# A change to a kernel

A Trainium2 kernel in Tile for eight cores. Each change is traced through the code before it is run; then its result is given, and at the end why.

## The inputs

From the reference program:

~~~python
kernel_name = 'mk_adaln_d1_jaxref_r4_396dff'
~~~

The reference program's inputs, by name, type and shape, before any split over the cores:

~~~text
L0_attn_x: bfloat16 [4, 1024, 256]
L0_attn_Wq: bfloat16 [256, 256]
L0_attn_bq: bfloat16 [256]
L0_attn_Wk: bfloat16 [256, 256]
L0_attn_bk: bfloat16 [256]
L0_attn_Wv: bfloat16 [256, 256]
L0_attn_bv: bfloat16 [256]
L0_attn_Wo: bfloat16 [256, 256]
L0_attn_bo: bfloat16 [256]
L0_ffn_wf: bfloat16 [256, 256]
L0_ffn_uf: bfloat16 [256, 256]
L0_ffn_bf: bfloat16 [256]
L0_ffn_wi: bfloat16 [256, 256]
L0_ffn_ui: bfloat16 [256, 256]
L0_ffn_bi: bfloat16 [256]
L0_ffn_wc: bfloat16 [256, 256]
L0_ffn_uc: bfloat16 [256, 256]
L0_ffn_bc: bfloat16 [256]
L0_ffn_wo: bfloat16 [256, 256]
L0_ffn_uo: bfloat16 [256, 256]
L0_ffn_bo: bfloat16 [256]
L0_ffn_in_c: bfloat16 [256]
L0_c: bfloat16 [4, 256]
L0_wmod: bfloat16 [256, 1536]
~~~

## The kernel

This version passes the check below. Lines that stand in the diff are not repeated here, as marked.

~~~python
from concourse import mybir
import concourse.bass as bass
from concourse.masks import make_identity
F32 = mybir.dt.float32
BF = mybir.dt.bfloat16
ACT = mybir.ActivationFunctionType
ALU = mybir.AluOpType
AX = mybir.AxisListType
ET = mybir.EngineType
# ... lines 10 to 15 stand in the diff
        "L0_attn_x": (ab, None, None),
        "L0_c": (ab, None),
        "L0_attn_Wq": ("hbm", None),
        "L0_attn_Wk": ("hbm", None),
        "L0_attn_Wv": ("hbm", None),
        "L0_attn_bq": ("hbm",),
        "L0_attn_bv": ("hbm",),
    }
def flat(ap):
    n = len(ap.shape)
    names = " ".join("abcdef"[: n - 1])
    return ap.rearrange(f"p {names} -> p ({names})")
def kernel(tc, ins, outs):
    nc = tc.nc
    with (
        tc.sbuf_pool(name="const", bufs=1) as cp,
        tc.sbuf_pool(name="stage", bufs=2) as stp,
        tc.sbuf_pool(name="probs", bufs=4) as pp,
        tc.sbuf_pool(name="ph2", bufs=2) as p2,
        tc.psum_pool(name="psS", bufs=2) as psS,
# ... lines 36 to 43 stand in the diff
    xt = cp.tile([128, 8, 256], BF, name="xt")
    c_row = cp.tile([1, 256], BF, name="c_row")
    wmod = cp.tile([128, 2, 1536], BF, name="wmod")
    wmod_d = ins["L0_wmod"].rearrange("(k p) f -> p k f", p=128)
    wraw = {nm: cp.tile([128, 256], BF, name=f"{nm}_raw") for nm in ("Wk", "Wq", "Wv")}
    bq_row = cp.tile([1, 2, 4, 32], BF, name="bq_row")
# ... lines 50 to 61 stand in the diff
    nc.sync.dma_start(
# ... lines 63 to 68 stand in the diff
    nc.sync.dma_start(out=xs2[:], in_=x_d[0, :, :].rearrange("(i s p) f -> p i s f", i=2, s=8))
# ... lines 70 to 77 stand in the diff
        nc.sync.dma_start(out=w[:], in_=ins["L0_ffn_" + nm].rearrange("(c p) f -> p c f", p=128))
# ... lines 79 to 94 stand in the diff
    nc.vector.memset(kmask[:], 0.0)
    for j in range(4):
        nc.vector.memset(selmask[32 * j : 32 * j + 16, 32 * j + 16 : 32 * j + 17], -SHIFT)
        nc.vector.memset(kmask[32 * j : 32 * j + 32, j : j + 1], 1.0)
# ... lines 99 to 161 stand in the diff
    for nm in ("Wk", "Wq"):
        pt = psW.tile([128, 2, 128], BF, name="w")
        for d in range(2):
            nc.tensor.transpose(pt[:, d, :], wraw[nm][:, 128 * d : 128 * d + 128], ident[:])
# ... lines 166 to 175 stand in the diff
            nc.tensor.matmul(ps[:, g : g + 1], lhsT=awk[:, g, d].rearrange("p j i -> p (j i)"), rhs=ones[:, 0:1], start=(d == 0), stop=(d == 1))
# ... lines 177 to 216 stand in the diff
        nc.vector.tensor_scalar(kZ[h][:, sl], kX[g][:, sl], kmask[:, j : j + 1], None, op0=ALU.mult)
# ... lines 218 to 227 stand in the diff
        nc.vector.tensor_scalar(qX[g][:, sl], pq[:], bqc[:, g : g + 1], 0.25, op0=ALU.add, op1=ALU.mult)
# ... lines 229 to 238 stand in the diff
        for t in range(4):
            kt = 4 * half + t
            for d in range(2):
                nc.tensor.matmul(pv[:, t, :], lhsT=hT[d][:, 128 * kt : 128 * kt + 128], rhs=wvT[:, d, :], start=False, stop=(t == 3 and d == 1), skip_group_check=True)
        nc.vector.tensor_copy(
            vaug[:, 4 * half : 4 * half + 4, :, 0:16].rearrange("p t h i -> p (t h) i"),
            pv[:].rearrange("p t (h i) -> p (t h) i", i=16),
# ... lines 246 to 265 stand in the diff
        S = St[u] = psS.tile([128, 2, 512], F32, name="S")
        for hh in range(2):
            h = 2 * pr + hh
            nc.tensor.matmul(S[:, hh, :], lhsT=kZ[h][:, 128 * kt : 128 * kt + 128], rhs=qX[h // 4][:, 512 * qb : 512 * qb + 512], start=True, stop=True)
# ... lines 270 to 281 stand in the diff
                    acc[:, hh, qt, :], lhsT=P[:, hh, 128 * qt : 128 * qt + 128], rhs=vaug[:, kt, 2 * pr + hh, :],
                    start=(kt == 0 and hh == 0 and qt == 0), stop=(kt == 7 and hh == 1 and qt == 3), skip_group_check=True,
                )
        if kt == 7:
            if pr == 0:
                atn[qb] = p2.tile([128, 4, 128], BF, name="atn")
            r = rall[:, qb, pr]
            nc.vector.reciprocal(r, acc[:, :, :, 16])
            for hh in range(2):
                h = 2 * pr + hh
                nc.vector.tensor_tensor(
                    atn[qb][:, :, 16 * h : 16 * h + 16], acc[:, hh, :, 0:16],
                    r[:, hh, :].unsqueeze(2).broadcast_to([128, 4, 16]), op=ALU.mult,
                )
    def send_att(qb):
        pt = psW.tile([128, 4, 128], BF, name="w")
        for qt in range(4):
            nc.tensor.transpose(pt[:, qt, :], atn[qb][:, qt, :], ident[:])
        attT = p2.tile([128, 512], BF, name="attT")
        nc.vector.tensor_copy(attT[:], flat(pt[:]))
        dst = attZ[qb][:, 64:1088].rearrange("p (r c) -> p r c", c=128)[:, :, 0:64]
        with tc.collective(replica_groups=GROUPS, shared_outs=[dst], sems=1) as cc:
            (sem,) = cc.sems
            inc = cc.remote_dma_broadcast_einops(
# ... lines 306 to 329 stand in the diff
                k_mask(h, lh)
            yield
        yield from q_proj(0, 1, psW, "w")
# ... lines 333 to 338 stand in the diff
                for o in range(2):
                    nc.tensor.transpose(pt[:, i, o, :], raw[:, o, 128 * i : 128 * i + 128], ident[:])
                if i == 0:
                    yield
            w = cp.tile([128, 2, 256], BF, name=f"{nm}_T")
# ... lines 344 to 349 stand in the diff
        W2["brow"] = brow
        yield
# ... lines 352 to 358 stand in the diff
        e0 = cp.tile([128, 2, 64], BF, name="e0")
        nc.vector.tensor_scalar(e0[:], ps[:, 0:2].unsqueeze(2).broadcast_to([128, 2, 64]), 2.0, None, op0=ALU.mult)
        W2["e0"] = e0
        modB = cp.tile([128, 4, 4], F32, name="modB")
        nc.vector.tensor_copy(flat(modB[:])[:, 0:8], ps[:, 8:16])
# ... lines 364 to 409 stand in the diff
        rs = p2.tile([128, 2], F32, name="rs2")
        x1 = p2.tile([128, 2, 256], F32, name="x1")
# ... lines 412 to 419 stand in the diff
                for hf in range(2):
                    R = 4 * b2 + 2 * bb + hf
                    o = 128 * R if bb else 128 * R + 64
                    nc.tensor.matmul(ps[:, b2, :], lhsT=az[:, o : o + 128], rhs=W2["wob"][:, 2 * b2 + bb, hf, :], start=False, stop=(b2 == 1 and bb == 1 and hf == 1), skip_group_check=True)
            yield
        for b2 in range(2):
            nc.vector.bn_stats(st[:, b2, :], ps[:, b2, :])
        for b2 in range(2):
            nc.vector.bn_aggr(mv[:, b2, :], st[:, b2, :])
        nc.vector.tensor_scalar(rs[:], mv[:, :, 1], EPS, None, op0=ALU.add)
        nc.gpsimd.tensor_tensor(rs[:], rs[:], mhalf[:, 0:2], op=ALU.pow)
        nc.vector.tensor_copy(x1[:], ps[:])
        yield
        yield
        for b2 in range(2):
            nc.vector.tensor_scalar(x1n[:, b2, :], ps[:, b2, :], mv[:, b2, 0:1], rs[:, b2 : b2 + 1], op0=ALU.subtract, op1=ALU.mult)
        yield
        h2 = p2.tile([128, 2, 2, 128], BF, name="h2")
        pt = psW.tile([128, 2, 2, 128], BF, name="w")
        for b2 in range(2):
            for i in range(2):
                nc.tensor.transpose(pt[:, b2, i, :], x1n[:, b2, 128 * i : 128 * i + 128], ident[:])
        for b in range(4):
            for i in range(2):
                sl = slice(64 * (b % 2), 64 * (b % 2) + 64)
                nc.vector.tensor_scalar(
                    h2[:, b // 2, i, sl], pt[:, b // 2, i, sl], W2["modB"][:, 2 + i, b : b + 1], W2["modB"][:, i, b : b + 1],
                    op0=ALU.mult, op1=ALU.add,
                )
        yield
        e = W2["e0"]
        Gs = {}
        def g_x(b):
            G = Gs[b] = psW.tile([128, 3, 2, 64], F32, name="w")
            first = True
            for n, nm in enumerate(("i", "c", "f")):
                for o in range(2):
                    osl = slice(128 * o, 128 * o + 128)
                    nc.tensor.matmul(G[:, n, o, :], lhsT=W2["brow"][:, n, osl], rhs=ones[:, 0:64], start=first, stop=False, skip_group_check=True)
                    first = False
                    for i in range(2):
                        nc.tensor.matmul(G[:, n, o, :], lhsT=W2["w" + nm][:, i, osl], rhs=h2[:, b // 2, i, 64 * (b % 2) : 64 * (b % 2) + 64], start=False, stop=False, skip_group_check=True)
                if n == 0:
                    yield
        yield from g_x(0)
        yield
        for b in range(4):
            G = Gs[b]
            for n, nm in enumerate(("i", "c", "f")):
                for o in range(2):
                    for i in range(2):
                        nc.tensor.matmul(G[:, n, o, :], lhsT=W2["u" + nm][:, i, 128 * o : 128 * o + 128], rhs=e[:, i, :], start=False, stop=(n == 2 and o == 1 and i == 1), skip_group_check=True)
            yield
            if b < 3:
                yield from g_x(b + 1)
            T = p2.tile([128, 3, 2, 64], F32, name="T")
            nc.scalar.activation(T[:, 0:2], G[:, 0:2], ACT.Tanh)
            nc.scalar.activation(T[:, 2], G[:, 2], ACT.Tanh)
            u1 = p2.tile([128, 2, 64], F32, name="u1")
            u2 = p2.tile([128, 2, 64], F32, name="u2")
            nc.vector.scalar_tensor_tensor(u1[:], T[:, 0], 1.0, T[:, 1], op0=ALU.add, op1=ALU.mult)
            nc.vector.scalar_tensor_tensor(u2[:], T[:, 2], 1.0, e[:], op0=ALU.add, op1=ALU.mult)
            if b < 3:
                en = p2.tile([128, 2, 64], BF, name="en")
                nc.vector.scalar_tensor_tensor(en[:], u2[:], 0.5, u1[:], op0=ALU.mult, op1=ALU.add)
            else:
                en = p2.tile([128, 2, 2, 64], BF, name="en2")
                for bb in range(2):
                    nc.vector.scalar_tensor_tensor(en[:, :, bb], u2[:], 0.5, u1[:], op0=ALU.mult, op1=ALU.add)
            e = en
            yield
            yield
        H = psW.tile([128, 2, 256], F32, name="w")
        nc.tensor.matmul(H[:], lhsT=ones[:], rhs=frow[:, 3:4, :].broadcast_to([128, 2, 256]), start=True, stop=False, skip_group_check=True)
        for b2 in range(2):
            for i in range(2):
                nc.tensor.matmul(H[:, b2, :], lhsT=h2[:, b2, i, :], rhs=W2["wo"][:, i, :], start=False, stop=False, skip_group_check=True)
        yield
# ... lines 498 to 545 stand in the diff
~~~

## The check

Each version is built for the chip and then run in the instruction-level simulator with its race detector on. The run must end, and the outputs must be finite and agree with the reference within bounds. A version can fail by a data race, a semaphore race, a deadlock, NaN or inf, wrong values, a read of memory that it has not written, or a refusal by the build. The simulator fills memory that was never written with NaN and refuses most reads of bytes that still belong to an earlier tile. Tile gives a tile its slot at its first write; tiles of one tag take their slots in the order in which the code first writes them, while other ready work may be reordered; a deadlock over slots is found when the kernel is built.

## Change 1, to the kernel above

~~~diff
--- before.py
+++ after.py
@@ -10,6 +10,8 @@
 GROUPS = [list(range(8))]
 EPS = 1e-5
 SHIFT = 1.7 / 12.8
+R_MIN, R_MAX = 1e-30, 1e28
+ENGS = {ET.PE, ET.Activation, ET.DVE, ET.SP}
 def input_shard_spec():
     ab = ("core_a", "core_b")
     return {
@@ -36,8 +38,11 @@
         tc.psum_pool(name="psA", bufs=2) as psA,
         tc.psum_pool(name="psW", bufs=2) as psW,
     ):
-        with tc.manual_schedule(engines={ET.PE, ET.Activation, ET.DVE, ET.SP}):
-            body(tc, nc, ins, outs[0], cp, stp, pp, p2, psS, psA, psW)
+        with tc.manual_schedule(engines=ENGS):
+            miss, repeat = body(tc, nc, ins, outs[0], cp, stp, pp, p2, psS, psA, psW)
+        redo = nc.values_load(miss[0:1, 0:1], min_val=0, max_val=1)
+        with tc.If(redo > 0):
+            repeat()
 def body(tc, nc, ins, out, cp, stp, pp, p2, psS, psA, psW):
     x_d = ins["L0_attn_x"]
     row = lambda nm: ins[nm].rearrange("(o f) -> o f", o=1)
@@ -50,12 +55,11 @@
     bvp = cp.tile([128, 128], BF, name="bvp")
     nc.vector.memset(bq_row[:], 0.0)
     nc.vector.memset(bvp[:], 0.0)
+    def load_x(t, n):
+        nc.sync.dma_start(out=xt[:, t : t + n, :], in_=x_d[0, 128 * t : 128 * (t + n), :].rearrange("(t p) f -> p t f", p=128))
+    load_x(0, 2)
     nc.scalar.dma_start(out=c_row[:], in_=ins["L0_c"][:, :])
-    for q in range(2):
-        nc.sync.dma_start(
-            out=xt[:, 4 * q : 4 * q + 4, :],
-            in_=x_d[0, 512 * q : 512 * q + 512, :].rearrange("(t p) f -> p t f", p=128),
-        )
+    load_x(2, 2)
     nc.scalar.dma_start(out=wmod[:, :, 0:512], in_=wmod_d[:, :, 0:512])
     nc.sync.dma_start(out=wraw["Wk"][:], in_=ins["L0_attn_Wk"][:, :])
     nc.sync.dma_start(out=wraw["Wq"][:], in_=ins["L0_attn_Wq"][:, :])
@@ -63,6 +67,7 @@
         out=bq_row[:, :, :, 0:16],
         in_=ins["L0_attn_bq"].rearrange("(o g j i) -> o g j i", o=1, g=2, j=4),
     )
+    load_x(4, 4)
     nc.sync.dma_start(out=wraw["Wv"][:], in_=ins["L0_attn_Wv"][:, :])
     nc.sync.dma_start(out=bvp[0:1, :], in_=row("L0_attn_bv"))
     xs2 = cp.tile([64, 2, 8, 256], BF, name="xs2")
@@ -70,8 +75,8 @@
     nc.sync.dma_start(out=wmod[:, :, 512:1536], in_=wmod_d[:, :, 512:1536])
     wo_a = cp.tile([128, 2, 256], BF, name="wo_a")
     nc.sync.dma_start(out=wo_a[:], in_=ins["L0_attn_Wo"].rearrange("(c p) f -> p c f", p=128))
-    bo4 = cp.tile([4, 256], BF, name="bo4")
-    nc.sync.dma_start(out=bo4[:], in_=row("L0_attn_bo").broadcast_to([4, 256]))
+    boB = cp.tile([128, 256], BF, name="boB")
+    nc.sync.dma_start(out=boB[:], in_=row("L0_attn_bo").broadcast_to([128, 256]))
     wf_raw = {}
     for nm in ("wi", "wc", "wf", "wo", "ui", "uc", "uf", "uo"):
         w = cp.tile([128, 2, 256], BF, name=f"{nm}_raw")
@@ -79,16 +84,14 @@
         wf_raw[nm] = w
     frow = cp.tile([128, 4, 256], BF, name="frow")
     inc_row = cp.tile([1, 256], BF, name="inc_row")
-    nc.gpsimd.memset(frow[:], 0.0)
-    for n, nm in enumerate(("bi", "bc", "bf", "bo")):
-        nc.sync.dma_start(out=frow[0:1, n, :], in_=row("L0_ffn_" + nm))
-    nc.sync.dma_start(out=inc_row[:], in_=row("L0_ffn_in_c"))
     ident = cp.tile([128, 128], BF, name="ident")
     make_identity(nc, ident[:])
-    mhalf = cp.tile([128, 4], F32, name="mhalf")
+    mhalf = cp.tile([128, 8], F32, name="mhalf")
     nc.gpsimd.memset(mhalf[:], -0.5)
     ones = cp.tile([128, 128], BF, name="ones")
     nc.vector.memset(ones[:], 1.0)
+    wz = cp.tile([128, 512], BF, name="wz")
+    nc.vector.memset(wz[:], 0.0)
     selmask = cp.tile([128, 128], BF, name="selmask")
     nc.vector.memset(selmask[:], 0.0)
     kmask = cp.tile([128, 4], F32, name="kmask")
@@ -99,63 +102,57 @@
     wT = {nm: cp.tile([128, 2, 2, 4, 32], BF, name=f"{nm}T") for nm in ("Wk", "Wq")}
     nc.vector.memset(wT["Wk"][:], 0.0)
     nc.vector.memset(wT["Wq"][:], 0.0)
-    vaug = cp.tile([128, 8, 8, 17], BF, name="vaug")
-    nc.gpsimd.memset(vaug[:, :, :, 16:17], 1.0)
-    attZ = [cp.tile([128, 1088], BF, name=f"attZ{i}") for i in range(2)]
-    for a in attZ:
-        nc.gpsimd.memset(a[:], 0.0)
     th = cp.tile([1, 256], F32, name="th")
     nc.scalar.activation(th[:], c_row[:], ACT.Tanh, scale=0.5)
+    sil = cp.tile([1, 256], BF, name="sil")
     hc = cp.tile([1, 256], F32, name="hc")
-    nc.vector.tensor_scalar(hc[:], c_row[:], 0.5, None, op0=ALU.mult)
-    sil = cp.tile([1, 256], BF, name="sil")
+    nc.scalar.activation(hc[:], c_row[:], ACT.Copy, scale=0.5)
     nc.vector.scalar_tensor_tensor(sil[:], th[:], 1.0, hc[:], op0=ALU.add, op1=ALU.mult)
     krow = cp.tile([128, 1], F32, name="krow")
     nc.vector.reduce_sum(krow[:], ident[:, 16:128:32], axis=AX.X)
-    ps = psW.tile([128, 512], F32, name="w")
+    xn = cp.tile([128, 8, 256], BF, name="xn")
+    hT = [cp.tile([128, 1024], BF, name=f"hT{d}") for d in range(2)]
+    st = cp.tile([128, 8, 6], F32, name="st")
+    mv = cp.tile([128, 8, 2], F32, name="mv")
+    rs = [cp.tile([128, 1], F32, name=f"rs{t}") for t in range(8)]
+    modA = cp.tile([128, 4], F32, name="modA")
+    def ln_stats(t):
+        nc.vector.bn_stats(st[:, t, :], xt[:, t, :])
+        nc.vector.bn_aggr(mv[:, t, :], st[:, t, :])
+        nc.gpsimd.tensor_scalar(rs[t][:], mv[:, t, 1:2], EPS, -0.5, op0=ALU.add, op1=ALU.pow)
+    def ln_apply(t):
+        nc.vector.tensor_scalar(xn[:, t, :], xt[:, t, :], mv[:, t, 0:1], rs[t][:], op0=ALU.subtract, op1=ALU.mult)
+    def h_transpose(hb, d, pool, tag, act=False):
+        pt = pool.tile([128, 4, 128], BF, name=tag)
+        for t in range(4):
+            nc.tensor.transpose(pt[:, t, :], xn[:, 4 * hb + t, 128 * d : 128 * d + 128], ident[:])
+        dst = hT[d][:, 512 * hb : 512 * hb + 512]
+        if act:
+            nc.scalar.activation(dst, flat(pt[:]), ACT.Identity, scale=modA[:, 2 + d : 3 + d], bias=modA[:, d : d + 1])
+        else:
+            nc.vector.tensor_scalar(dst, flat(pt[:]), modA[:, 2 + d : 3 + d], modA[:, d : d + 1], op0=ALU.mult, op1=ALU.add)
+    def warm(n):
+        ps = psW.tile([128, 512], F32, name="w")
+        for _ in range(n):
+            nc.tensor.matmul(ps[:], lhsT=ones[:], rhs=wz[:], start=True, stop=True)
+    warm(6)
+    ps = psA.tile([128, 512], F32, name="acc")
     for k in range(2):
         nc.tensor.matmul(ps[:, k : k + 1], lhsT=sil[0:1, 128 * k : 128 * k + 128], rhs=ones[0:1, 0:1], start=True, stop=True)
     scT = cp.tile([128, 2], BF, name="scT")
-    nc.vector.tensor_copy(scT[:], ps[:, 0:2])
-    scs = cp.tile([128, 8, 2], BF, name="scs")
-    scall = cp.tile([128, 8, 2], BF, name="scall")
-    xn = cp.tile([128, 8, 256], BF, name="xn")
-    hT = [cp.tile([128, 1024], BF, name=f"hT{d}") for d in range(2)]
-    lnt = []
-    def ln_stats(hb):
-        st = stp.tile([128, 4, 6], F32, name="st")
-        mv = stp.tile([128, 4, 2], F32, name="mv")
-        rs = stp.tile([128, 4], F32, name="rs")
-        for t in range(4):
-            nc.vector.bn_stats(st[:, t, :], xt[:, 4 * hb + t, :])
-        for t in range(4):
-            nc.vector.bn_aggr(mv[:, t, :], st[:, t, :])
-        nc.vector.tensor_scalar(rs[:], mv[:, :, 1], EPS, None, op0=ALU.add)
-        nc.gpsimd.tensor_tensor(rs[:], rs[:], mhalf[:], op=ALU.pow)
-        lnt.append((mv, rs))
-    def ln_apply(hb):
-        mv, rs = lnt[hb]
-        for t in range(4):
-            nc.vector.tensor_scalar(
-                xn[:, 4 * hb + t, :], xt[:, 4 * hb + t, :], mv[:, t, 0:1], rs[:, t : t + 1],
-                op0=ALU.subtract, op1=ALU.mult,
-            )
-    def h_transpose(hb):
-        for d in range(2):
-            pt = psA.tile([128, 4, 128], BF, name="acc")
-            for t in range(4):
-                nc.tensor.transpose(pt[:, t, :], xn[:, 4 * hb + t, 128 * d : 128 * d + 128], ident[:])
-            dst = hT[d][:, 512 * hb : 512 * hb + 512]
-            if d == 0:
-                nc.scalar.activation(dst, flat(pt[:]), ACT.Identity, scale=modA[:, 2:3], bias=modA[:, 0:1])
-            else:
-                nc.vector.tensor_scalar(dst, flat(pt[:]), modA[:, 3:4], modA[:, 1:2], op0=ALU.mult, op1=ALU.add)
+    nc.scalar.activation(scT[:], ps[:, 0:2], ACT.Copy)
+    warm(3)
     ln_stats(0)
-    ps = psW.tile([128, 512], F32, name="w")
+    ln_stats(1)
+    ln_stats(2)
+    ln_apply(0)
+    ln_stats(3)
+    for t in range(1, 4):
+        ln_apply(t)
+    ps = psA.tile([128, 512], F32, name="acc")
     for m in range(4):
         for k in range(2):
             nc.tensor.matmul(ps[:, m : m + 1], lhsT=wmod[:, k, 128 * m : 128 * m + 128], rhs=scT[:, k : k + 1], start=(k == 0), stop=(k == 1))
-    modA = cp.tile([128, 4], F32, name="modA")
     nc.scalar.activation(modA[:, 0:2], ps[:, 0:2], ACT.Copy)
     nc.scalar.activation(modA[:, 2:4], ps[:, 2:4], ACT.Copy, bias=1.0)
     awk = cp.tile([128, 2, 2, 4, 32], BF, name="awk")
@@ -166,10 +163,10 @@
         src = pt[:].rearrange("p d (g j i) -> p g d j i", g=2, j=4)
         for d in range(2):
             nc.scalar.activation(wT[nm][:, :, d, :, 0:16], src[:, :, d], ACT.Copy)
-    ln_apply(0)
-    ln_stats(1)
-    h_transpose(0)
     nc.scalar.activation(awk[:], wT["Wk"][:], ACT.Abs)
+    warm(3)
+    h_transpose(0, 0, psA, "acc", act=True)
+    h_transpose(0, 1, psA, "acc")
     ps = psW.tile([128, 512], F32, name="w")
     for g in range(2):
         for d in range(2):
@@ -177,40 +174,30 @@
     for g in range(2):
         nc.tensor.matmul(ps[:, 2 + g : 3 + g], lhsT=bq_row[0:1, g].rearrange("o j i -> o (j i)"), rhs=ones[0:1, 0:1], start=True, stop=True)
     kb = cp.tile([128, 4], F32, name="kb")
-    nc.scalar.activation(kb[:], ps[:, 0:4], ACT.Copy)
+    nc.vector.tensor_copy(kb[:], ps[:, 0:4])
     bqc = kb[:, 2:4]
     sel = cp.tile([128, 2, 128], BF, name="sel")
-    ln_apply(1)
     for g in range(2):
         nc.vector.tensor_scalar(sel[:, g, :], selmask[:], kb[:, g : g + 1], None, op0=ALU.mult)
-    h_transpose(1)
-    nc.vector.tensor_copy(scs[:], scT[:].unsqueeze(1).broadcast_to([128, 8, 2]))
-    xr = cp.tile([64, 2, 8, 256], BF, name="xr")
-    xrow = cp.tile([128, 2, 2, 256], BF, name="xrow")
-    with tc.collective(replica_groups=GROUPS, shared_outs=[xr[:], scall[:]], sems=1) as cc:
-        (sem,) = cc.sems
-        inc = cc.remote_dma_broadcast_einops(scall[:], scs[:], remote_sem=sem, rearrange="R p S f -> S p R f")
-        for i in range(2):
-            inc += cc.remote_dma_broadcast_einops(xr[:, i], xs2[:, i], remote_sem=sem, rearrange="R p S f -> S p R f")
-        cc.wait_inc(sem, inc, acquire=[xr[:], scall[:]])
-    xr_v = xr[:].rearrange("p i (b bb h) f -> bb h p i b f", b=2, bb=2)
-    for bb in range(2):
-        for i in range(2):
-            nc.sync.dma_start(out=xrow[64 * bb : 64 * bb + 64, i], in_=xr_v[bb, 0][:, i])
+    warm(3)
     kX = [cp.tile([128, 1024], BF, name=f"kX{g}") for g in range(2)]
     qX = [cp.tile([128, 1024], BF, name=f"qX{g}") for g in range(2)]
     kZ = [cp.tile([128, 1024], BF, name=f"kZ{h}") for h in range(8)]
+    km1 = cp.tile([128, 4], F32, name="km1")
+    nc.gpsimd.tensor_tensor(km1[:], kmask[:], krow[:].broadcast_to([128, 4]), op=ALU.mult)
+    vaug = cp.tile([128, 8, 8, 17], BF, name="vaug")
+    nc.gpsimd.memset(vaug[:, :, :, 16:17], 1.0)
+    attZ = [cp.tile([128, 1088], BF, name=f"attZ{i}") for i in range(2)]
+    rowmask = cp.tile([128, 1], F32, name="rowmask")
     def wcol(nm, g, d):
         return wT[nm][:, g, d].rearrange("p j i -> p (j i)")
-    def k_proj(g, lh, pool, tag, act=False):
+    def k_proj(g, lh, pool, tag):
         pk = pool.tile([128, 512], F32, name=tag)
         for d in range(2):
             nc.tensor.matmul(pk[:], lhsT=wcol("Wk", g, d), rhs=hT[d][:, 512 * lh : 512 * lh + 512], start=(d == 0), stop=(d == 1))
-        dst = kX[g][:, 512 * lh : 512 * lh + 512]
-        if act:
-            nc.scalar.activation(dst, pk[:], ACT.Identity, bias=krow[:])
-        else:
-            nc.vector.tensor_scalar(dst, pk[:], krow[:], None, op0=ALU.add)
+        return pk
+    def k_evac(g, lh, pk):
+        nc.vector.tensor_scalar(kX[g][:, 512 * lh : 512 * lh + 512], pk[:], krow[:], None, op0=ALU.add)
     def k_mask(h, lh):
         g, j = h // 4, h % 4
         sl = slice(512 * lh, 512 * lh + 512)
@@ -218,10 +205,10 @@
     def q_proj(g, qb, pool, tag):
         pq = pool.tile([128, 512], F32, name=tag)
         sl = slice(512 * qb, 512 * qb + 512)
-        aq = stp.tile([128, 512], BF, name="aq")
         for d in range(2):
             nc.tensor.matmul(pq[:], lhsT=wcol("Wq", g, d), rhs=hT[d][:, sl], start=(d == 0), stop=(d == 1))
         yield
+        aq = stp.tile([128, 512], BF, name="aq")
         nc.scalar.activation(aq[:], pq[:], ACT.Abs, bias=bqc[:, g : g + 1])
         yield
         nc.tensor.matmul(pq[:], lhsT=sel[:, g, :], rhs=aq[:], start=False, stop=True, skip_group_check=True)
@@ -229,10 +216,10 @@
         yield
     wvT = cp.tile([128, 2, 128], BF, name="wvT")
     def v_weights():
-        pt = psA.tile([128, 2, 128], BF, name="acc")
+        pt = psW.tile([128, 2, 128], BF, name="w")
         for d in range(2):
             nc.tensor.transpose(pt[:, d, :], wraw["Wv"][:, 128 * d : 128 * d + 128], ident[:])
-        nc.vector.tensor_copy(wvT[:], pt[:])
+        nc.scalar.activation(wvT[:], pt[:], ACT.Copy)
     def v_proj(half, pool, tag):
         pv = pool.tile([128, 4, 128], F32, name=tag)
         nc.tensor.matmul(pv[:], lhsT=ones[:], rhs=bvp[:].unsqueeze(1).broadcast_to([128, 4, 128]), start=True, stop=False, skip_group_check=True)
@@ -246,20 +233,20 @@
         )
         if half == 0:
             nc.vector.tensor_scalar(vaug[0:1, 0, :, 0:16], vaug[0:1, 0, :, 0:16], 0.5, None, op0=ALU.mult)
-    k_proj(0, 0, psW, "w", act=True)
     qg = q_proj(0, 0, psW, "w")
     next(qg)
-    k_mask(0, 0)
-    k_mask(1, 0)
+    pk = k_proj(0, 0, psW, "w")
     next(qg)
+    def k_direct(h):
+        nc.vector.tensor_scalar(kZ[h][:, 0:512], pk[:], kmask[:, h : h + 1], km1[:, h : h + 1], op0=ALU.mult, op1=ALU.add)
+    k_direct(0)
     next(qg)
-    v_weights()
+    k_direct(1)
     rall = cp.tile([128, 2, 4, 2, 4], F32, name="rall")
-    units = [(qb, pr, kt) for qb in range(2) for pr in range(4) for kt in range(8)]
     St, Pt = {}, {}
     atn = {}
     accs = {}
-    def emit_S(u):
+    def emit_S(units, u):
         if u >= len(units):
             return
         qb, pr, kt = units[u]
@@ -270,12 +257,12 @@
     def emit_exp(u):
         P = Pt[u] = pp.tile([128, 2, 512], BF, name="P")
         nc.scalar.activation(P[:], St.pop(u)[:], ACT.Exp)
-    def emit_AV(u):
+    def emit_AV(units, u):
         qb, pr, kt = units[u]
         P = Pt.pop(u)
         if kt == 0:
-            accs[0] = psA.tile([128, 2, 4, 17], F32, name="acc")
-        acc = accs[0]
+            accs[pr] = psA.tile([128, 2, 4, 17], F32, name="acc")
+        acc = accs[pr]
         for hh in range(2):
             for qt in range(4):
                 nc.tensor.matmul(
@@ -306,24 +293,55 @@
                 dst, attT[:].rearrange("p (s l) -> p s l", s=8), remote_sem=sem, rearrange="R p S f -> S p R f",
             )
             cc.wait_inc(sem, inc, acquire=[dst])
+    scs = cp.tile([128, 8, 2], BF, name="scs")
+    scall = cp.tile([128, 8, 2], BF, name="scall")
+    nc.gpsimd.tensor_copy(scs[:], scT[:].unsqueeze(1).broadcast_to([128, 8, 2]))
+    xr = cp.tile([64, 2, 8, 256], BF, name="xr")
+    xrow = cp.tile([128, 2, 2, 256], BF, name="xrow")
+    with tc.collective(replica_groups=GROUPS, shared_outs=[xr[:], scall[:]], sems=1) as cc:
+        (sem,) = cc.sems
+        inc = cc.remote_dma_broadcast_einops(scall[:], scs[:], remote_sem=sem, rearrange="R p S f -> S p R f")
+        for i in range(2):
+            inc += cc.remote_dma_broadcast_einops(xr[:, i], xs2[:, i], remote_sem=sem, rearrange="R p S f -> S p R f")
+        cc.wait_inc(sem, inc, acquire=[xr[:], scall[:]])
+    for a in attZ:
+        nc.gpsimd.memset(a[:], 0.0)
+    nc.gpsimd.memset(frow[:], 0.0)
+    for n, nm in enumerate(("bi", "bc", "bf", "bo")):
+        nc.sync.dma_start(out=frow[0:1, n, :], in_=row("L0_ffn_" + nm))
+    nc.sync.dma_start(out=inc_row[:], in_=row("L0_ffn_in_c"))
+    xr_v = xr[:].rearrange("p i (b bb h) f -> bb h p i b f", b=2, bb=2)
+    for bb in range(2):
+        for i in range(2):
+            nc.sync.dma_start(out=xrow[64 * bb : 64 * bb + 64, i], in_=xr_v[bb, 0][:, i])
     W2 = {}
     def projections_rest():
-        k_proj(0, 1, psW, "w")
-        k_mask(0, 1)
-        k_mask(1, 1)
-        yield
+        v_weights()
         v_proj(0, psW, "w")
         yield
+        k_direct(2)
+        k_direct(3)
+        for t in range(4, 8):
+            ln_stats(t)
+        yield
+        for t in range(4, 8):
+            ln_apply(t)
+        yield
+        for d in range(2):
+            h_transpose(1, d, psW, "w")
+        yield
+        yield
+        p = k_proj(0, 1, psW, "w")
+        k_evac(0, 1, p)
+        for h in range(4):
+            k_mask(h, 1)
+        yield
         v_proj(1, psW, "w")
         yield
-        for h in (2, 3):
-            for lh in range(2):
-                k_mask(h, lh)
-        yield
-        k_proj(1, 0, psW, "w")
-        yield
-        k_proj(1, 1, psW, "w")
-        yield
+        for lh in range(2):
+            p = k_proj(1, lh, psW, "w")
+            k_evac(1, lh, p)
+            yield
         yield from q_proj(1, 0, psW, "w")
         for h in range(4, 8):
             for lh in range(2):
@@ -333,6 +351,42 @@
         yield from q_proj(1, 1, psW, "w")
     def prep():
         scale = {"wi": 0.5, "wf": 0.5, "wc": 1.0, "wo": 1.0, "ui": 0.25, "uf": 0.25, "uc": 0.5, "uo": 0.5}
+        def clamp(dst, src, tmp):
+            sg, ab = tmp
+            nc.gpsimd.tensor_scalar(sg, src, 0.0, -0.5, op0=ALU.is_ge, op1=ALU.add)
+            nc.gpsimd.tensor_tensor(ab, src, sg, op=ALU.mult)
+            nc.gpsimd.tensor_scalar(ab, ab, 4.0, 0.5, op0=ALU.mult, op1=ALU.max)
+            nc.gpsimd.tensor_tensor(dst, ab, sg, op=ALU.mult)
+        sc4b = cp.tile([128, 2, 4, 64], BF, name="sc4b")
+        sc4 = scall[:, 0::2, :]
+        nc.vector.tensor_copy(sc4b[:], sc4.rearrange("p b k -> p k b").unsqueeze(3).broadcast_to([128, 2, 4, 64]))
+        gF = cp.tile([128, 6, 256], F32, name="gF")
+        tA = cp.tile([128, 6, 256], F32, name="tA")
+        tB = cp.tile([128, 6, 256], F32, name="tB")
+        gaB = cp.tile([128, 4, 256], BF, name="gaB")
+        gbB = cp.tile([128, 2, 256], BF, name="gbB")
+        for n in range(2):
+            ps = psW.tile([128, 2, 256], F32, name="w")
+            for m in range(2):
+                for k in range(2):
+                    nc.tensor.matmul(
+                        ps[:, m, :], lhsT=scall[:, 2 * (2 * n + m), k : k + 1].broadcast_to([128, 128]),
+                        rhs=wmod[:, k, 512:768], start=(k == 0), stop=(k == 1),
+                    )
+            nc.vector.tensor_copy(gF[:, 2 * n : 2 * n + 2, :], ps[:])
+            yield
+        ps = psW.tile([128, 2, 256], F32, name="w")
+        for b2 in range(2):
+            for k in range(2):
+                nc.tensor.matmul(
+                    ps[:, b2, :], lhsT=sc4b[:, k, 2 * b2 : 2 * b2 + 2, :].rearrange("p b l -> p (b l)"),
+                    rhs=wmod[:, k, 1280:1536], start=(k == 0), stop=(k == 1),
+                )
+        nc.vector.tensor_copy(gF[:, 4:6, :], ps[:])
+        clamp(gaB[:], gF[:, 0:4, :], (tA[:, 0:4, :], tB[:, 0:4, :]))
+        clamp(gbB[:], gF[:, 4:6, :], (tA[:, 4:6, :], tB[:, 4:6, :]))
+        W2["gbB"] = gbB
+        yield
         for nm, raw in [("Wo", wo_a)] + list(wf_raw.items()):
             pt = psW.tile([128, 2, 2, 128], BF, name="w")
             for i in range(2):
@@ -344,6 +398,15 @@
             nc.vector.tensor_scalar(flat(w[:]), flat(pt[:]), scale.get(nm, 1.0), None, op0=ALU.mult)
             W2[nm] = w
             yield
+            if nm == "Wo":
+                wob = cp.tile([128, 4, 2, 256], BF, name="wob")
+                bogaB = cp.tile([128, 2, 256], BF, name="bogaB")
+                for b in range(4):
+                    nc.gpsimd.tensor_tensor(wob[:, b], w[:], gaB[:, b : b + 1, :].broadcast_to([128, 2, 256]), op=ALU.mult)
+                for bb in range(2):
+                    sl = slice(64 * bb, 64 * bb + 64)
+                    nc.gpsimd.tensor_tensor(bogaB[sl], boB[sl].unsqueeze(1).broadcast_to([64, 2, 256]), gaB[sl, bb::2, :], op=ALU.mult)
+                W2["wob"], W2["bogaB"] = wob, bogaB
         brow = cp.tile([128, 3, 256], BF, name="brow")
         nc.vector.tensor_scalar(brow[:, 0::2, :], frow[:, 0:3:2, :], 0.5, None, op0=ALU.mult)
         nc.vector.tensor_copy(brow[:, 1, :], frow[:, 1, :])
@@ -352,7 +415,6 @@
         ps = psW.tile([128, 512], F32, name="w")
         for k in range(2):
             nc.tensor.matmul(ps[:, k : k + 1], lhsT=inc_row[0:1, 128 * k : 128 * k + 128], rhs=ones[0:1, 0:1], start=True, stop=True)
-        sc4 = scall[:, 0::2, :]
         for m in range(4):
             for k in range(2):
                 nc.tensor.matmul(ps[:, 8 + 4 * m : 12 + 4 * m], lhsT=wmod[:, k, 768 + 128 * m : 896 + 128 * m], rhs=sc4[:, :, k], start=(k == 0), stop=(k == 1))
@@ -364,46 +426,7 @@
         nc.vector.tensor_scalar(flat(modB[:])[:, 8:16], ps[:, 16:24], 1.0, None, op0=ALU.add)
         W2["modB"] = modB
         yield
-        gg = []
-        for n, col in enumerate((512, 1280)):
-            ps = psW.tile([4, 256], F32, name="w")
-            for k in range(2):
-                nc.tensor.matmul(ps[:], lhsT=sc4[:, :, k], rhs=wmod[:, k, col : col + 256], start=(k == 0), stop=(k == 1))
-            sg = cp.tile([4, 256], F32, name=f"sg{n}")
-            nc.vector.tensor_scalar(sg[:], ps[:], 0.0, -0.5, op0=ALU.is_ge, op1=ALU.add)
-            ab = cp.tile([4, 256], F32, name=f"ab{n}")
-            nc.vector.scalar_tensor_tensor(ab[:], sg[:], 4.0, ps[:], op0=ALU.mult, op1=ALU.mult)
-            g_ = cp.tile([4, 256], F32, name=f"g{n}")
-            nc.vector.scalar_tensor_tensor(g_[:], ab[:], 0.5, sg[:], op0=ALU.max, op1=ALU.mult)
-            gg.append(g_)
-            yield
-        selb = cp.tile([128, 4, 64], BF, name="selb")
-        self_ = cp.tile([4, 4, 128], F32, name="self_")
-        nc.vector.tensor_copy(selb[:], ident[:, 0:4].unsqueeze(2).broadcast_to([128, 4, 64]))
-        nc.vector.tensor_copy(self_[:], ident[0:4, 0:4].unsqueeze(2).broadcast_to([4, 4, 128]))
-        self2 = cp.tile([4, 4, 64], F32, name="self2")
-        nc.vector.tensor_copy(self2[:], ident[0:4, 0:4].unsqueeze(2).broadcast_to([4, 4, 64]))
-        W2["selb"] = selb
-        boga = cp.tile([128, 256], BF, name="boga")
-        nc.vector.memset(boga[:], 0.0)
-        nc.vector.tensor_tensor(boga[0:4, :], bo4[:], gg[0][:], op=ALU.mult)
-        W2["boga"] = boga
-        yield
-        wob = cp.tile([128, 4, 2, 256], BF, name="wob")
-        gbB = cp.tile([128, 2, 256], BF, name="gbB")
-        for b in range(4):
-            ps = psW.tile([128, 256], F32, name="w")
-            nc.tensor.matmul(ps[:], lhsT=self_[:, b, :], rhs=gg[0][:], start=True, stop=True)
-            for hf in range(2):
-                nc.vector.tensor_tensor(wob[:, b, hf, :], ps[:], W2["Wo"][:, hf, :], op=ALU.mult)
-            yield
-        ps = psW.tile([128, 2, 256], F32, name="w")
-        for b2 in range(2):
-            nc.tensor.matmul(ps[:, b2, :], lhsT=self2[:, 2 * b2 : 2 * b2 + 2, :].rearrange("p b l -> p (b l)"), rhs=gg[1][:], start=True, stop=True)
-        nc.vector.tensor_copy(gbB[:], ps[:])
-        W2["wob"], W2["gbB"] = wob, gbB
-        yield
-    def phase2(piece):
+    def phase2(piece, flags=False):
         az = attZ[piece]
         st = p2.tile([128, 2, 6], F32, name="st2")
         mv = p2.tile([128, 2, 2], F32, name="mv2")
@@ -412,8 +435,7 @@
         x1n = p2.tile([128, 2, 256], BF, name="x1n")
         ps = psW.tile([128, 2, 256], F32, name="w")
         nc.tensor.matmul(ps[:], lhsT=ident[:], rhs=xrow[:, piece], start=True, stop=False, skip_group_check=True)
-        for b2 in range(2):
-            nc.tensor.matmul(ps[:, b2, :], lhsT=W2["selb"][:, 2 * b2 : 2 * b2 + 2, :].rearrange("p b l -> p (b l)"), rhs=W2["boga"][:], start=False, stop=False, skip_group_check=True)
+        nc.tensor.matmul(ps[:], lhsT=ident[:], rhs=W2["bogaB"][:], start=False, stop=False, skip_group_check=True)
         yield
         for b2 in range(2):
             for bb in range(2):
@@ -498,48 +520,103 @@
         for i in range(2):
             nc.tensor.matmul(H[:], lhsT=flat(e[:])[:, 128 * i : 128 * i + 128], rhs=W2["uo"][:, i : i + 1, :].broadcast_to([128, 2, 256]), start=False, stop=(i == 1), skip_group_check=True)
         yield
-        y = p2.tile([128, 2, 256], BF, name="y")
+        y = p2.tile([128, 514], BF, name="y")
         tt = p2.tile([128, 2, 256], BF, name="tt")
         for b2 in range(2):
             nc.scalar.activation(tt[:, b2], H[:, b2], ACT.Tanh)
             nc.vector.tensor_tensor(tt[:, b2], tt[:, b2], W2["gbB"][:, b2], op=ALU.mult)
-            nc.vector.tensor_tensor(y[:, b2], tt[:, b2], x1[:, b2], op=ALU.add)
-        yield
-        ya = p2.tile([128, 8, 2, 256], BF, name="ya")
+            nc.vector.tensor_tensor(y[:, 256 * b2 : 256 * b2 + 256], tt[:, b2], x1[:, b2], op=ALU.add)
+        if flags:
+            nc.vector.tensor_copy(y[:, 512:514], W2["good"][:].broadcast_to([128, 2]))
+        else:
+            nc.vector.memset(y[:, 512:514], 0.0)
+        yield
+        ya = p2.tile([128, 8, 514], BF, name="ya")
         with tc.collective(replica_groups=GROUPS, shared_outs=[ya[:]], sems=1) as cc:
             (sem,) = cc.sems
-            inc = cc.remote_dma_broadcast_einops(ya[:], y[:], remote_sem=sem, repeat="R p t f -> S p R t f")
+            inc = cc.remote_dma_broadcast_einops(ya[:], y[:], remote_sem=sem, repeat="R p f -> S p R f")
             cc.wait_inc(sem, inc, acquire=[ya[:]])
         yield
         od = out.rearrange("(b bb) (i r p) f -> i bb b p r f", bb=2, i=2, r=8)
         for bb in range(2):
             for b2 in range(2):
-                nc.sync.dma_start(out=od[piece, bb, b2], in_=ya[64 * bb : 64 * bb + 64, :, b2, :])
+                nc.sync.dma_start(out=od[piece, bb, b2], in_=ya[64 * bb : 64 * bb + 64, :, 256 * b2 : 256 * b2 + 256])
+        W2["ya"] = ya
+        yield
+    def count_good():
+        lim = cp.tile([128, 4], F32, name="lim")
+        good = cp.tile([128, 1], BF, name="good")
+        rv = rall[:].rearrange("p a b c d -> p (a b c d)")
+        nc.vector.tensor_reduce(lim[:, 0:1], rv, axis=AX.X, op=ALU.min)
+        nc.vector.tensor_reduce(lim[:, 1:2], rv, axis=AX.X, op=ALU.max)
+        nc.vector.tensor_scalar(lim[:, 2:3], lim[:, 0:1], R_MIN, None, op0=ALU.is_ge)
+        nc.vector.tensor_scalar(lim[:, 3:4], lim[:, 1:2], R_MAX, None, op0=ALU.is_le)
+        okb = cp.tile([128, 1], BF, name="okb")
+        nc.vector.tensor_tensor(okb[:], lim[:, 2:3], lim[:, 3:4], op=ALU.mult)
+        ps = psW.tile([128, 512], F32, name="w")
+        nc.tensor.matmul(ps[:, 0:1], lhsT=ones[:], rhs=okb[:], start=True, stop=True)
+        nc.vector.tensor_copy(good[:], ps[:, 0:1])
+        W2["good"] = good
     def side():
         yield from projections_rest()
         yield from prep()
         while not started[0]:
             yield
-        for _ in range(6):
+        for _ in range(10):
             yield
         yield from phase2(0)
+    def true_max_shift():
+        nc.vector.tensor_scalar(rowmask[:], krow[:], -1.0, 1.0, op0=ALU.mult, op1=ALU.add)
+        mx = cp.tile([128, 4, 128], BF, name="mx")
+        m1 = cp.tile([128, 1], F32, name="m1")
+        nc.vector.memset(mx[:], 0.0)
+        for g in range(2):
+            nc.vector.tensor_scalar(qX[g][:], qX[g][:], rowmask[:], None, op0=ALU.mult)
+            for qb in range(2):
+                for qt in range(4):
+                    for j in range(4):
+                        S = psS.tile([128, 2, 512], F32, name="S")
+                        o = 512 * qb + 128 * qt
+                        for kh in range(2):
+                            nc.tensor.matmul(S[:, kh, :], lhsT=qX[g][:, o : o + 128], rhs=kZ[4 * g + j][:, 512 * kh : 512 * kh + 512], start=True, stop=True)
+                        nc.vector.tensor_reduce(m1[:], flat(S[:]), axis=AX.X, op=ALU.max)
+                        nc.vector.tensor_scalar(mx[:, qt, 32 * j + 16 : 32 * j + 17], m1[:], -1.0, None, op0=ALU.mult)
+                pt = psW.tile([128, 4, 128], BF, name="w")
+                for qt in range(4):
+                    nc.tensor.transpose(pt[:, qt, :], mx[:, qt, :], ident[:])
+                sl = slice(512 * qb, 512 * qb + 512)
+                nc.vector.tensor_tensor(qX[g][:, sl], qX[g][:, sl], flat(pt[:]), op=ALU.add)
     started = [False]
-    sg = side()
-    emit_S(0)
-    emit_S(1)
-    next(sg)
-    for u in range(len(units)):
-        emit_exp(u)
-        emit_S(u + 2)
-        if u == 0:
-            next(sg)
-        emit_AV(u)
+    half = lambda qb, a, b: [(qb, pr, kt) for k0 in (0, 4) for pr in (a, b) for kt in range(k0, k0 + 4)]
+    whole = lambda qb, *prs: [(qb, pr, kt) for pr in prs for kt in range(8)]
+    def attention(units, sg):
+        emit_S(units, 0)
+        emit_S(units, 1)
         next(sg, None)
-        if units[u][1:] == (3, 7) and units[u][0] == 0:
-            send_att(0)
-            started[0] = True
+        for u in range(len(units)):
+            emit_exp(u)
+            emit_S(units, u + 2)
+            emit_AV(units, u)
+            next(sg, None)
+            if units[u] == (0, 3, 7):
+                send_att(0)
+                started[0] = True
+        for _ in sg:
+            pass
+    attention(half(0, 0, 1) + whole(0, 2, 3) + whole(1, 0, 1, 2, 3), side())
     send_att(1)
-    for _ in sg:
+    count_good()
+    for _ in phase2(1, flags=True):
         pass
-    for _ in phase2(1):
-        pass
+    cnt = cp.tile([128, 1], F32, name="cnt")
+    miss = cp.tile([128, 1], mybir.dt.int32, name="miss")
+    nc.vector.tensor_reduce(cnt[:], W2["ya"][:, :, 512], axis=AX.X, op=ALU.min)
+    nc.vector.tensor_scalar(miss[:], cnt[:], 127.5, None, op0=ALU.is_lt)
+    def repeat():
+        true_max_shift()
+        attention(whole(0, 0, 1, 2, 3) + whole(1, 0, 1, 2, 3), iter(()))
+        send_att(1)
+        for piece in range(2):
+            for _ in phase2(piece):
+                pass
+    return miss, repeat
~~~

### Trace

1. The hunks, in order.
 - Constants `R_MIN`, `R_MAX`, `ENGS`; `kernel` now loads `miss` into a register and wraps `repeat()` in `tc.If`.
 - The loads of `xt` become 2+2+4 blocks; `bo4` becomes `boB` [128,256]; the `frow` and `inc_row` loads move down; `wz` is new.
 - Layer norm runs per tile (`st`, `mv`, `rs[t]`), with the power on GpSimd; `warm` writes psW tiles; the first small products move to psA.
 - The K path: `k_direct` reads `pk` in PSUM; `km1` is new; `k_proj` and `k_evac` are split.
 - The first collective, and the `attZ` and `frow` fills, move below `send_att`.
 - `projections_rest` is reordered; `prep` makes gates on all partitions (`gF`, `gaB`, `gbB`, `wob`, `bogaB`).
 - `y` and `ya` grow to 514 columns; `count_good`, `true_max_shift`, `attention` and `repeat` are new; `accs` is keyed by `pr`.

2. Loads. `load_x(0,2)`, `(2,2)`, `(4,4)` cover tiles 0..7. `ln_stats(0..3)` runs in the prologue and 4..7 in `projections_rest`. The GpSimd `tensor_scalar(rs[t][:], mv[:, t, 1:2], EPS, -0.5, add, pow)` has SBUF operands only, which the Trainium skill's PSUM page requires of GpSimd. The value is (var+eps)^-0.5, as before.

3. `warm`: `ones` and `wz` are memset first; each matmul has `start=True`, its output is 2 KiB (one bank) and nobody reads it. PSUM totals 2×2 banks for S, 2 for psA and 2 for psW: 8. Closed.

4. `k_direct`: pk·kmask + kmask·krow equals (pk+krow)·kmask. `km1` is written by GpSimd from `kmask` and `krow`, both in SBUF and both earlier. `kX[0][:, 0:512]` is now never written; is it read? `k_mask` on group 0 is called only with `lh=1`, after `k_evac(0, 1, p)`; group 1 gets both halves from the evacuation loop. Not read.

5. psW slots around `pk`. The prologue holds `pq` and `pk`, two of two. The third `next(qg)` evacuates `pq`. Then `v_weights` takes a tile and `v_proj(0)` another, while `pk` lives until `k_direct(3)` in the following trip. Does `pv` wait for `pk`? DVE reaches `k_direct(2)` only after copying `pv`, so a strictly rotating allocator would give a cycle. Slots are allocated from the free pool: the weight tile `pt` takes the slot of `pq`, is released by the ACT copy into `wvT`, and `pv` takes that slot. That ACT copy precedes `emit_exp(0)` and depends only on the transposes. There is no cycle with a free pool; this remains the tightest slot point.

6. Order of the attention feed. `half(0,0,1)` gives pr0 kt0-3, pr1 kt0-3, pr0 kt4-7, pr1 kt4-7. Number the side trips N0 (before the loop), N1 after u0, and so on.
 - N0: V for kt 0-3, before AV(0).
 - N1: `k_direct(2)` and `(3)`; S(4), the first of pr1, is emitted at u=2.
 - N2 apply, N3 transposes, N4 empty, N5 (after u4) second-half K for heads 0-3; S(8) is emitted at u=6.
 - N6 (after u5): V for kt 4-7; AV(8) is later.
 - N7, N8: K group 1; N9-N11 `q_proj(1,0)`; N12 and N13 mask heads 4 and 5, after u11 and u12; S(16) is emitted at u=14. Heads 6 and 7 follow at N14 and N15; S(24) comes at u=22.
 - `q_proj(0,1)` and `q_proj(1,1)` follow, well before S(32) at u=30.
 Every reader follows its writer.

7. Two open accumulators. `accs[0]` and `accs[1]` are separate tiles, each 544 bytes in its own bank, so `start` at kt 0 of pr1 does not clear the written bits of pr0. pr2's first write at u=16 waits for the release of pr0, whose last PE write is u=11 and whose DVE reads follow at kt 7. No cycle. Each `rall[:, qb, pr]` is written once by each of eight (qb, pr) pairs, so all 64 columns are filled before `count_good`.

8. First collective. `scs` comes from `scT` by GpSimd; `xs2` by DMA. `attZ` is memset before the `send_att` collectives in the code. `frow` is memset before its row loads. The reader `sc4b` sits after the wait with `acquire=[xr[:], scall[:]]`. No wait is lost with the move.

9. `prep` gates. `scall[:, 2*b, k:k+1].broadcast_to([128,128])` as stationary puts batch b's gate in every row; the two column halves of `ps` are opened and closed one after the other, so the second `start` disturbs no open group. `clamp`: sg=±0.5, ab=|x|/2, then max(2|x|, 0.5), times sg: the old formula. Its inputs are `gF`, `tA`, `tB` in SBUF, not PSUM, so GpSimd may read them. `gbB` uses rows 0-63 for batch 2·b2 and 64-127 for 2·b2+1, as `self2` did.

10. `wob[:, b]` = w·gaB[b], both [128,2,256]. `bogaB[sl]` uses `gaB[sl, bb::2, :]`, batches bb and bb+2, matching column index b2. `matmul(ps, ident, bogaB)` without `start` adds onto the `xrow` term whose bits the first matmul set. `gaB` now rounds to bf16, a small change beside bf16 weights.

11. Space. New are mainly `gF`, `tA`, `tB` (18 KiB), `gaB` 2, `sc4b` 1, `wz` 1, `mx` 1, `bogaB` 1 and a few bytes of `ya` and `y`; about 9.5 KiB of gate and selector tiles leave. The large tiles seen total well under the 208 KiB usable.

12. Flag path. `good` is 128 when every row is fine, exact in bf16; `y[:, 512:514]` is filled in both branches of `flags`. `ya[:, :, 512]` holds eight counts; min < 127.5 gives int32 `miss`. Every core sees the same eight counts, so all branch alike. `W2["ya"]` is piece 1's tile when `cnt` is read, because `phase2(1, flags=True)` runs last. Output slices `256*b2 : 256*b2+256` have shape [64,8,256], matching `od[piece, bb, b2]`.

13. `repeat`. `rowmask` zeroes the shift rows; minus each head's max goes to column 32j+16 and, transposed, to the matching row, where `kZ` holds 1. `attention` with `iter(())` passes every `next(sg, None)`. It needs psS 2, psA 2 and psW at most 2 tiles, and evacuates each. `tc.If` takes it as one unit. Whether the builder accepts collectives there is not visible in the printed lines; the Trainium skill does not say. If the sums lie in range, the block is built but not executed.

14. psW in the tail. `send_att(0)` takes one tile while side work in `prep` holds at most one across a yield; `phase2(0)` starts only after `started[0]` and ten yields. `attention` drains `sg` before `send_att(1)` and `count_good`. Closed.

15. Weighing. No certain fault was met. The riskiest access is the DVE read of `pk` in `k_direct(2)` after two further psW tiles; the ACT copy `nc.scalar.activation(wvT[:], pt[:], ACT.Copy)` frees the slot that `pv` needs. The remaining doubt is the conditional block with collectives and the slot choice of step 5. The forecast is a pass.

Verdict before the run: it passes the check (chance of passing: 70 in 100).

### Result

The version was refused by the build.

~~~text
AssertionError: tensor_scalar on nc.gpsimd: op0=add and op1=pow must each be one of bypass, add, subtract, mult, max, min, is_equal, is_gt, is_ge, is_le, is_lt, the Pool engine's TENSOR_SCALAR op set (neuron-cc: NCC_IXCG966 "Instruction engine check failed (Pool)"; a bit-vector op pair is a Vector-engine-only form there, NCC_IBIR766). not_equal and the bit-vector ops run on nc.vector.tensor_scalar; divide, pow, mod and abs_max on neither engine's tensor_scalar
~~~

## Trying a fix

The message refuses a `tensor_scalar` on `nc.gpsimd` whose pair is `op0=add` and `op1=pow`: `pow` is outside the Pool engine's set for this instruction, and by the last sentence no engine's `tensor_scalar` takes it. The only printed line with that pair is the one in `ln_stats`, which change 1 wrote as `nc.gpsimd.tensor_scalar(rs[t][:], mv[:, t, 1:2], EPS, -0.5, op0=ALU.add, op1=ALU.pow)`. Step 2 checked its memory and its value, not its operators. The version before added `EPS` on the Vector engine and raised to the power with `nc.gpsimd.tensor_tensor` against `mhalf`; `phase2` still does so. A repair can supply the power through that form, per tile. Moving the pair to `nc.vector` would be refused too. The two other printed Pool `tensor_scalar` lines, in `clamp`, use `is_ge` with `add` and `mult` with `max`, all in the set.

~~~diff
--- before.py
+++ after.py
@@ -120,5 +120,6 @@
         nc.vector.bn_stats(st[:, t, :], xt[:, t, :])
         nc.vector.bn_aggr(mv[:, t, :], st[:, t, :])
-        nc.gpsimd.tensor_scalar(rs[t][:], mv[:, t, 1:2], EPS, -0.5, op0=ALU.add, op1=ALU.pow)
+        nc.vector.tensor_scalar(rs[t][:], mv[:, t, 1:2], EPS, None, op0=ALU.add)
+        nc.gpsimd.tensor_tensor(rs[t][:], rs[t][:], mhalf[:, 0:1], op=ALU.pow)
     def ln_apply(t):
         nc.vector.tensor_scalar(xn[:, t, :], xt[:, t, :], mv[:, t, 0:1], rs[t][:], op0=ALU.subtract, op1=ALU.mult)
~~~

Both instructions have the form the passing kernel used, `mhalf` is filled with -0.5 before the first `ln_stats`, and `rs[t]` still holds (var + EPS) to the power -0.5 before `ln_apply(t)`. No tile is added, and the extra Vector instruction waits for nothing new. The refusal came early in the build, so later parts are untested: the psW slots around `pk`, the space total, and the collectives inside `tc.If`. These keep the chance moderate. Chance of passing: 62 in 100.

The patched version passed the check.

The run confirms that the refused pair was the fault and that nothing behind it fails the check: the psW slots and the space pass, and the build accepts the collectives under `tc.If`; the output does not show whether that block was executed. It was not run on a chip. The patch cures the fault. It gives up the one-instruction form and takes the addition of `EPS` back to the Vector engine; the message's list has `add`, so `nc.gpsimd` was open for it.

## Why change 1 failed

The deciding rule is a build rule, stated by the message itself: the ops that an engine accepts are set per instruction, and a power is outside the set of `tensor_scalar`. Before the change the layer norm was protected by its split form, with the exponent as a second tensor, `mhalf`, in `nc.gpsimd.tensor_tensor`. Shapes, memory and order play no part.

On a chip. The build refuses this version, so no program exists and nothing reaches a chip.

The trace in hindsight. Step 2 went wrong. It quoted the very instruction, checked that its operands lie in SBUF and that the value is right, and took the op pair to be legal for the engine. The printed code held a warning: every other printed power, in the old `ln_stats` and in the unchanged lines of `phase2`, is a `tensor_tensor` against `mhalf`, an operand tile of -0.5 that a legal scalar exponent would make needless. After the change the first layer norm no longer read `mhalf`, though the same diff widened it to `[128, 8]`.

Step 9 likewise checked the formula of `clamp` and the memory of its operands, but not its op pairs; those happen to be allowed.

Steps 5, 13 and 15 spent the doubt on the psW slots and the conditional block; the patched version keeps both unchanged and passes.

To carry over. When a change fuses two instructions into one `tensor_scalar` or moves it to GpSimd, check each ALU op against that engine's set for that instruction, as well as the operands' memory; an op accepted in `tensor_tensor` need not be accepted in `tensor_scalar`.
